# A change to a kernel

A Trainium2 kernel in raw Bass for eight cores. Each change is traced through the code before it is run; then its result is given, and at the end why.

## The inputs

From the reference program:

~~~python
kernel_name = 'mk_seq_preln_d1_jaxref_1024_6e90f3'
~~~

The reference program's inputs, by name, type and shape, before any split over the cores:

~~~text
L0_attn_x: float32 [8, 2048, 1024]
L0_attn_ln_gamma: float32 [1024]
L0_attn_ln_beta: float32 [1024]
L0_attn_light_qkv_w: float32 [1024, 1536]
L0_attn_light_out_w: float32 [512, 1024]
L0_attn_q_route_tok: float32 [1024]
L0_attn_kv_route_tok: float32 [1024]
L0_attn_heavy_gamma: float32 [1024]
L0_attn_heavy_q_w: float32 [1024, 512]
L0_attn_heavy_kv_w: float32 [8, 128, 1024]
L0_attn_heavy_null_kv: float32 [2, 8, 64]
L0_attn_heavy_out_w: float32 [512, 1024]
L0_attn_null_q_token: float32 [1024]
L0_ffn_Wg: float32 [8, 1024]
L0_ffn_W1: float32 [8, 2048, 1024]
L0_ffn_b1: float32 [8, 2048]
L0_ffn_A1: float32 [8, 16, 1024]
L0_ffn_B1: float32 [8, 2048, 16]
L0_ffn_W2: float32 [8, 1024, 2048]
L0_ffn_b2: float32 [8, 1024]
L0_ffn_A2: float32 [8, 16, 2048]
L0_ffn_B2: float32 [8, 1024, 16]
L0_ffn_W3: float32 [8, 2048, 1024]
L0_ffn_b3: float32 [8, 2048]
L0_ffn_A3: float32 [8, 16, 1024]
L0_ffn_B3: float32 [8, 2048, 16]
~~~

## The kernel

This version passes the check below. Parts that the changes do not touch are left out, as marked.

~~~python
import math
import numpy as np
import ml_dtypes
import concourse.bass as bass
import concourse.mybir as mybir
from concourse.bass_utils import run_bass_kernel_spmd
F32 = mybir.dt.float32
BF16 = mybir.dt.bfloat16
I32 = mybir.dt.int32
AF = mybir.ActivationFunctionType
ALU = mybir.AluOpType
AX = mybir.AxisListType
BF = ml_dtypes.bfloat16
# ... lines 14 to 19 stand in the diff
    pos = np.arange(2048, dtype=np.float64)[:, None] * invf[None]
    cs = np.concatenate([np.cos(pos), np.sin(pos)], axis=1).astype(np.float32)
    c["cs"] = np.ascontiguousarray(cs.reshape(16, 128, 64).transpose(1, 0, 2))
    i_idx = np.arange(128)[:, None]
    j_idx = np.arange(256)[None, :]
    ok = (j_idx - i_idx >= 0) & (j_idx - i_idx <= 128)
    m = [ok, ok & (j_idx >= 64), ok & (j_idx < 192)]
    m = [np.tile(np.where(v, 0.0, -1e30), (1, 2)) for v in m]
    c["maskb"] = np.ascontiguousarray(np.stack(m, 1).astype(BF))
    c["idbf"] = np.eye(128, dtype=BF)
    c["idf"] = np.eye(128, dtype=np.float32)
    c["ones_f"] = np.ones((128, 128), np.float32)
    c["im99"] = np.broadcast_to(np.arange(8, dtype=np.float32) - 99.0, (128, 8)).copy()
    c["tri"] = np.triu(np.ones((128, 128), np.float32), 1).astype(BF)
    c["ones_bb"] = np.ones((128, 128), BF)
    c["ebase"] = np.broadcast_to(np.arange(8, dtype=np.float32) * STR, (128, 8)).copy()
    c["epad"] = c["ebase"] + np.arange(128, dtype=np.float32)[:, None]
# ... lines 37 to 42 stand in the diff
    return c
def _host_layout(inputs):
    g = lambda k: np.ascontiguousarray(np.asarray(inputs[k], dtype=np.float32))
    L = {}
    x = np.asarray(inputs["L0_attn_x"], dtype=np.float32)
    L["_x"] = [np.ascontiguousarray(x[b]) for b in range(8)]
    L["wqkv"] = g("L0_attn_light_qkv_w")
    L["wlo"] = np.ascontiguousarray(
        g("L0_attn_light_out_w").reshape(2, 2, 2, 64, 1024).transpose(0, 2, 1, 3, 4)
        .reshape(512, 1024))
    L["whq"] = g("L0_attn_heavy_q_w")
    hkv = g("L0_attn_heavy_kv_w")
    L["wk_t"] = np.ascontiguousarray(hkv[:, 0:64, :].transpose(2, 0, 1).reshape(1024, 512))
    L["wv_t"] = np.ascontiguousarray(hkv[:, 64:128, :].transpose(2, 0, 1).reshape(1024, 512))
    L["whout"] = g("L0_attn_heavy_out_w")
    nkv = g("L0_attn_heavy_null_kv")
    nkb = np.zeros((128, 4, 8), np.float32)
    nvb = np.zeros((8, 512), np.float32)
    for h in range(8):
        nkb[64 * (h % 2):64 * (h % 2) + 64, h // 2, h] = nkv[0, h]
        nvb[h, 64 * h:64 * h + 64] = nkv[1, h]
    L["nkb"] = nkb
    L["nvb"] = nvb
    L["gb"] = np.ascontiguousarray(np.concatenate(
        [g("L0_attn_ln_gamma").reshape(8, 128).T, g("L0_attn_ln_beta").reshape(8, 128).T,
         g("L0_attn_heavy_gamma").reshape(8, 128).T], axis=1))
    L["nullq_row"] = np.ascontiguousarray(g("L0_attn_null_q_token").reshape(1, 1024))
    L["toks"] = np.ascontiguousarray(np.broadcast_to(
        np.concatenate([g("L0_attn_q_route_tok"), g("L0_attn_kv_route_tok")])[None],
        (128, 2048)))
    w1, w3, w2 = g("L0_ffn_W1"), g("L0_ffn_W3"), g("L0_ffn_W2")
    w13 = np.stack([w1, w3], 1).reshape(8, 2, 8, 2, 128, 8, 128)
    L["w13h"] = np.ascontiguousarray(w13.transpose(0, 2, 6, 3, 1, 5, 4)).reshape(8, 8, 128, 4096)
    L["w2h"] = np.ascontiguousarray(
        w2.transpose(0, 2, 1).reshape(8, 4, 4, 128, 1024).transpose(0, 1, 3, 2, 4))
    a13 = np.zeros((8, 128, 8, 64), np.float32)
    a13[..., 0:16] = g("L0_ffn_A1").transpose(0, 2, 1).reshape(8, 8, 128, 16).transpose(0, 2, 1, 3)
    a13[..., 32:48] = g("L0_ffn_A3").transpose(0, 2, 1).reshape(8, 8, 128, 16).transpose(0, 2, 1, 3)
    L["a13"] = a13
    L["b13"] = np.ascontiguousarray(np.stack(
        [g("L0_ffn_B1").transpose(0, 2, 1), g("L0_ffn_B3").transpose(0, 2, 1)], 1))
    L["a2h"] = np.ascontiguousarray(
        g("L0_ffn_A2").transpose(0, 2, 1).reshape(8, 16, 128, 16).transpose(0, 2, 1, 3))
    L["b2t"] = np.ascontiguousarray(g("L0_ffn_B2").transpose(0, 2, 1))
    bia = np.zeros((24, 2048), np.float32)
    bia[0:8] = g("L0_ffn_b1")
    bia[8:16] = g("L0_ffn_b3")
    bia[16:24, 0:1024] = g("L0_ffn_b2")
    L["bias"] = bia
    L["wgp"] = np.ascontiguousarray(g("L0_ffn_Wg").T.reshape(8, 128, 8).transpose(1, 0, 2))
    return L
class Prog:
    def __init__(self, nc):
        self.nc = nc
        self.q = {e: [] for e in ENGS}
        self.h = {e: nc.alloc_semaphore("e_" + e) for e in ENGS[:4]}
        self.n = dict.fromkeys(ENGS, 0)
        self.d = {}
    def do(self, eng, emit, *waits):
        self.n[eng] += 1
        self.q[eng].append((waits, emit, self.h[eng], 1))
        return (self.h[eng], self.n[eng])
    def dma(self, eng, name, emit, *waits):
        if name not in self.d:
            self.d[name] = [self.nc.alloc_semaphore("d_" + name), 0]
        d = self.d[name]
        d[1] += 16
        self.q[eng].append((waits, emit, d[0], 16))
        return (d[0], d[1])
    def part(self, eng, emit, *waits):
        self.q[eng].append((waits, emit, None, 0))
    def run(self, name, tails):
        with self.nc.Block(name) as blk:
            for e in ENGS:
                def body(E, ops=self.q[e], tail=tails[e]):
                    seen = {}
                    for waits, emit, h, k in ops:
                        for w in waits:
                            if w is not None and seen.get(id(w[0]), 0) < w[1]:
                                E.wait_ge(*w)
                                seen[id(w[0])] = w[1]
                        if h is None:
                            emit(E)
                        else:
                            emit(E).then_inc(h, k)
                    tail(E)
                getattr(blk, e)(body)
def build():
    nc = bass.Bass("TRN2", target_bir_lowering=False)
    dr = {}
    for nm, shp, dt in [
            ("x", (2048, 1024), F32),
            ("wqkv", (1024, 1536), F32), ("wlo", (512, 1024), F32),
            ("whq", (1024, 512), F32), ("wk_t", (1024, 512), F32),
            ("wv_t", (1024, 512), F32), ("whout", (512, 1024), F32),
            ("nkb", (128, 4, 8), F32), ("nvb", (8, 512), F32), ("gb", (128, 24), F32),
            ("nullq_row", (1, 1024), F32), ("toks", (128, 2048), F32),
            ("w13h", (8, 8, 128, 4096), F32), ("w2h", (8, 4, 128, 4, 1024), F32),
            ("a13", (8, 128, 8, 64), F32), ("b13", (8, 2, 16, 2048), F32),
            ("a2h", (8, 128, 16, 16), F32),
            ("b2t", (8, 16, 1024), F32), ("bias", (24, 2048), F32),
# ... lines 144 to 150 stand in the diff
            ("idf", (128, 128), F32), ("ones_f", (128, 128), F32)]:
        dr[nm] = nc.dram_tensor(nm, list(shp), dt, kind="ExternalInput").ap()
    out_d = nc.dram_tensor("out", [2176, 1024], F32, kind="ExternalOutput").ap()
    xg = nc.dram_tensor("xg", [8 * STR, 528], I32, kind="Internal").ap()
    bsp = nc.dram_tensor("bsp", [24, 3, 2048], BF16, kind="Internal").ap()
    xq = nc.dram_tensor("xq", [2048, RW], F32, kind="Internal").ap()
    xk = nc.dram_tensor("xk", [2048, RW], F32, kind="Internal").ap()
    hrow = nc.dram_tensor("hrow", [1025, 1024], F32, kind="Internal").ap()
    BASE = (nc.sbuf_base + 31) & ~31
    P = Prog(nc)
    def sat(name, shape, dt, a):
        n = 1
        for v in shape[1:]:
            n *= v
        assert a + n * (2 if dt == BF16 else 4) <= 212_800, name
        return nc.alloc_sbuf_tensor_at(name, list(shape), dt, offset=BASE + a)
    class Region:
        def __init__(self, a, end):
            self.a, self.end = a, end
        def __call__(self, name, shape, dt):
            t = sat(name, shape, dt, self.a)
            n = 1
            for v in shape[1:]:
                n *= v
            self.a += (n * (2 if dt == BF16 else 4) + 31) & ~31
            assert self.a <= self.end, (name, self.a, self.end)
            return t
    pall = nc.alloc_psum_tensor("pall", [128, 4096], F32)
    def bank(i, n=1):
        return pall[:, 512 * i:512 * (i + n)]
    lightT = sat("lightT", [128, 4, 2048], BF16, 0)
    rowsF = sat("rowsF", [128, 16, RW], F32, 16384)
    xT = sat("xT", [128, 8, STR], BF16, 65536)
    wqkv = sat("wqkv", [128, 8, 1536], BF16, 100352)
    lq = sat("lq", [128, 4, 2048], BF16, 124928)
    lk = sat("lk", [128, 4, STR], BF16, 141312)
    lv = sat("lv", [128, 17, 512], BF16, 158720)
    xr = [sat(f"xr{i}", [128, 1024], F32, a) for i, a in enumerate(
        [176128, 180224, 184320, 188416, 0, 4096, 8192, 12288])]
    junk_s = sat("junk_s", [128, 1024], F32, 192512)
    toks = sat("toks", [128, 2, 1024], F32, 196608)
    R = Region(204800, 212_800)
    idf = R("idf", [128, 128], F32)
    idbf = R("idbf", [128, 128], BF16)
    maskb = R("maskb", [128, 3, 512], BF16)
    gb = R("gb", [128, 24], F32)
    trib = R("trib", [128, 128], BF16)
    onb = R("onb", [128, 128], BF16)
    ones_f = R("ones_f", [128, 128], F32)
    tokf = R("tokf", [128, 2, 16], F32)
    nkb = R("nkb", [128, 4, 8], BF16)
    nvb = R("nvb", [8, 512], BF16)
    zlr = R("zlr", [1, 640], BF16)
    hidx = R("hidx", [128, 16], I32)
    Q = Region(186368, 188416)
    MV = sat("MV", [128, 16, 2], F32, 61696)
    Z = Region(61696 + 128, 65536)
    s_rc = Z("s_rc", [128, 2, 16], F32)
    bst = [Z(f"bst{i}", [128, 12], F32) for i in range(4)]
    nmean = [Z(f"nmean{i}", [128, 4], F32) for i in range(2)]
    v3 = [Z(f"v3{i}", [128, 3, 4], F32) for i in range(2)]
    l3 = [Z(f"l3{i}", [128, 3, 4], F32) for i in range(2)]
    r3 = [Z(f"r3{i}", [128, 3, 4], F32) for i in range(2)]
    nb2 = [Z(f"nb2{i}", [128, 4], F32) for i in range(2)]
    h1 = [Z(f"h1{i}", [128, 4], F32) for i in range(2)]
    h2 = [Z(f"h2{i}", [128, 4], F32) for i in range(2)]
    smx = Z("smx", [128, 2], F32)
    smT = Z("smT", [2, 4], F32)
    na = Z("na", [128, 2], F32)
    mk = Z("mk", [128, 2], F32)
    mc = Z("mc", [128, 2], F32)
    ngm = Z("ngm", [128, 2], F32)
    psm = Z("psm", [128, 2], F32)
    lnS = Z("lnS", [128, 2], F32)
    u_rc = Z("u_rc", [128, 2, 16], F32)
    e_rc = Z("e_rc", [128, 2, 16], F32)
    n_rc = Z("n_rc", [128, 2, 16], F32)
    zb = Z("zb", [128, 2, 16], F32)
    lb = Z("lb", [128, 2, 16], F32)
    eqb = Z("eqb", [128, 2, 16], BF16)
    lbb = Z("lbb", [128, 2, 16], BF16)
    selb = Z("selb", [128, 2, 16], BF16)
    sel = Z("sel", [128, 2, 16], F32)
    pw = Z("pw", [128, 2, 16], F32)
# ... lines 235 to 241 stand in the diff
    flag = Z("flag", [128, 1], I32)
    posi = Z("posi", [128, 2, 16], I32)
    xld = {}
    def xload(c, *waits):
        xld[c] = P.dma("sync", f"xr{c % 8}", lambda E: E.dma_start(
            xr[c % 8][:, :], dr["x"][128 * c:128 * c + 128, :]), *waits)
    for c in range(8):
        xload(c)
    cst = {}
    for t, nm in [(idbf, "idbf"), (gb, "gb"), (toks, "toks"), (idf, "idf")]:
        d = dr[nm]
        if nm == "toks":
            d = d.rearrange("p (r f) -> p r f", r=2)
        cst[nm] = P.dma("scalar", "c_" + nm, lambda E, t=t, d=d: E.dma_start(t[...], d))
    for t, nm in [(maskb, "maskb"), (trib, "tri"), (onb, "ones_bb"), (ones_f, "ones_f")]:
        cst[nm] = P.dma("scalar", "c_more", lambda E, t=t, nm=nm: E.dma_start(t[...], dr[nm]))
# ... lines 258 to 263 stand in the diff
    pz = P.do("gpsimd", lambda E: E.memset(xT[:, :, STR - 64:STR], 0.0))
    wl = {}
    for i, nm in enumerate("qkv"):
        wl[nm] = P.dma("gpsimd", "w" + nm, lambda E, i=i: E.dma_start(
            wqkv[:, :, 512 * i:512 * i + 512],
            dr["wqkv"][:, 512 * i:512 * i + 512].rearrange("(c p) f -> p c f", p=128)), xld[2])
    nl = P.dma("gpsimd", "nl", lambda E: E.dma_start(nkb[...], dr["nkb"]))
    nl = P.dma("gpsimd", "nl", lambda E: E.dma_start(nvb[...], dr["nvb"]))
    pzl = P.do("gpsimd", lambda E: E.memset(zlr[:, :], 0.0))
    pzr = P.do("gpsimd", lambda E: E.memset(rowsF[:, :, 576:RW], 0.0))
    kz = P.do("gpsimd", lambda E: E.memset(lk[:, :, 0:64], 0.0))
    kz = P.do("gpsimd", lambda E: E.memset(lk[:, :, STR - 64:STR], 0.0))
    V = lambda fn, *w: P.do("vector", fn, *w)
    A = lambda fn, *w: P.do("scalar", fn, *w)
    T = lambda fn, *w: P.do("tensor", fn, *w)
    G = lambda fn, *w: P.do("gpsimd", fn, *w)
    xn_t, sc_t, ev_t, st_t = {}, {}, {}, {}
    pTA = bank(0, 4).bitcast(BF16).rearrange("p (d t) -> p d t", d=8)
    EPS = 1e-5
    def moments(q):
        b = q % 2
        ag = None
        for c in range(4 * q, 4 * q + 4):
            for n in range(2):
                a = V(lambda E, c=c, n=n: E.bn_stats(
                    bst[c % 4][:, 6 * n:6 * n + 6], xr[c % 8][:, 512 * n:512 * n + 512]), xld[c],
                    ag if n == 0 else None)
            ag = V(lambda E, c=c: E.bn_aggr(MV[:, c, :], bst[c % 4][:, :]), a)
        mean, var = MV[:, 4 * q:4 * q + 4, 0], MV[:, 4 * q:4 * q + 4, 1]
        V(lambda E: E.tensor_scalar(v3[b][:, 0, :], var, EPS, None, ALU.add), ag,
          st_t.get(("h", q - 2)))
        V(lambda E: E.tensor_scalar(v3[b][:, 1, :], var, 1.0 + EPS, EPS * EPS, ALU.mult,
                                    ALU.add))
        a = V(lambda E: E.tensor_scalar(v3[b][:, 2, :], var, 1e-30, None, ALU.max))
        st_t["m", q] = V(lambda E: E.tensor_scalar(nmean[b][:, :], mean, -1.0, None, ALU.mult))
        a = A(lambda E: E.activation(l3[b][...], v3[b][...], AF.Ln), a)
        st_t["l", q] = A(lambda E: E.activation(r3[b][...], l3[b][...], AF.Exp, scale=-0.5), a)
    def roots(q):
        b = q % 2
        a = V(lambda E: E.tensor_tensor(l3[b][...], r3[b][...], r3[b][...], ALU.mult),
              st_t["l", q])
        a = V(lambda E: E.tensor_tensor(l3[b][...], l3[b][...], v3[b][...], ALU.mult), a)
        a = V(lambda E: E.tensor_scalar(l3[b][...], l3[b][...], -0.5, 1.5, ALU.mult, ALU.add), a)
        r = V(lambda E: E.tensor_tensor(r3[b][...], r3[b][...], l3[b][...], ALU.mult), a)
        st_t["r", q] = V(lambda E: E.tensor_tensor(nb2[b][:, :], nmean[b][:, :], r3[b][:, 1, :],
                                                   ALU.mult), r, st_t["m", q],
                         xn_t.get(4 * q - 5))
        a = V(lambda E: E.tensor_tensor(v3[b][...], v3[b][...], r3[b][...], ALU.mult), r)
        V(lambda E: E.tensor_tensor(h1[b][:, :], v3[b][:, 1, :], r3[b][:, 0, :], ALU.mult), a)
        a = V(lambda E: E.tensor_tensor(h2[b][:, :], v3[b][:, 0, :], r3[b][:, 2, :], ALU.mult), a)
        st_t["h", q] = V(lambda E: E.scalar_tensor_tensor(
            rowsF[:, 4 * q:4 * q + 4, 576], h2[b][:, :], 32e12, h1[b][:, :], ALU.min, ALU.mult),
            a, csl, pzr)
    def tile(c):
        q, i = divmod(c, 4)
        b = q % 2
        xn_t[c] = A(lambda E: E.activation(rowsF[:, c, 0:512].bitcast(BF16), xr[c % 8][:, :],
                                           AF.Identity, bias=nb2[b][:, i:i + 1],
                                           scale=r3[b][:, 1, i:i + 1]), st_t["r", q])
        for r in range(2):
            sc_t[c] = V(lambda E, r=r: E.scalar_tensor_tensor(
                junk_s[:, :], xr[c % 8][:, :], nmean[b][:, i:i + 1], toks[:, r, :], ALU.add,
                ALU.mult, accum_out=s_rc[:, r, c:c + 1]), cst["toks"], sc_t.get("last"),
                st_t["m", q])
            sc_t["last"] = sc_t[c]
        if c + 8 < 16:
            xload(c + 8, xn_t[c], sc_t[c])
        if i == 3:
            sc_t["q"] = V(lambda E: E.tensor_tensor(
                s_rc[:, :, 4 * q:4 * q + 4], s_rc[:, :, 4 * q:4 * q + 4],
                r3[b][:, 0, :].unsqueeze(1).to_broadcast([128, 2, 4]), ALU.mult), sc_t[c],
                st_t["r", q])
        def tr(E):
            for d in range(8):
                ins = E.transpose(pTA[:, d, 128 * i:128 * i + 128],
                                  rowsF[:, c, 64 * d:64 * d + 64].bitcast(BF16), idbf[:, :])
            return ins
        T(tr, xn_t[c], cst["idbf"], ev_t.get((q - 1, 7)))
    def evict(gq):
        tt = (P.h["tensor"], P.n["tensor"])
        for d in range(8):
            ev_t[gq, d] = A(lambda E, d=d: E.activation(
                xT[:, d, 64 + 512 * gq:64 + 512 * gq + 512], pTA[:, d, :], AF.Identity,
                bias=gb[:, 8 + d:9 + d], scale=gb[:, d:d + 1]), tt, cst["gb"])
# ... lines 348 to 362 left out
            dst, src, sc = lv[:, j, :], po, 1.0
            w.append(pz)
            w.append(ev_t[gq, 7])
        else:
            o = 0 if what == "q" else 512
            def f(E):
                for d in range(8):
                    ins = E.matmul(po, wqkv[:, d, o + 128 * j:o + 128 * j + 128],
                                   xT[:, d, 64 + 512 * gq:64 + 512 * gq + 512],
                                   start=(d == 0), stop=(d == 7))
                return ins
            if what == "q":
                dst, src, sc = lq[:, j, 512 * gq:512 * gq + 512], po, 0.125
            else:
                dst, src, sc = lk[:, j, 64 + 512 * gq:64 + 512 * gq + 512], po, 1.0
            w += [ev_t[gq, 7]]
        m = T(f, *w)
        if flip:
            rfree[b] = A(lambda E: E.activation(dst, src, AF.Copy, scale=sc), m)
        else:
            rfree[b] = V(lambda E: E.tensor_scalar(dst, src, sc, None, ALU.mult), m)
        (v_t if what == "v" else qk_t)[what, j, gq] = rfree[b]
        return rfree[b]
    RPS = bank(7)
    b7 = [None]
    def T7(fn, *w):
        return T(fn, b7[0], *w)
    def R7(eng, fn, *w):
        b7[0] = P.do(eng, fn, *w)
        return b7[0]
    steps = []
    def bc2(t):
        return t.unsqueeze(2).to_broadcast([128, 2, 16])
    logk = math.log(1152.0)
    rt = {}
    def r_max():
        a = V(lambda E: E.tensor_reduce(smx[:, :], s_rc[...], axis=AX.X, op=ALU.max), sc_t["q"])
        a = T7(lambda E: E.transpose(RPS[0:2, 0:128], smx[:, :], idf[:, :]), a, cst["idf"])
        a = R7("vector", lambda E: E.tensor_reduce(smT[:, 2:3], RPS[0:2, 0:128], axis=AX.X,
                                                   op=ALU.max), a)
        a = V(lambda E: E.tensor_scalar(smT[:, 0:2], idf[0:2, 0:2], smT[:, 2:3], None,
                                        ALU.mult), a)
        a = T7(lambda E: E.matmul(RPS[:, 128:130], ones_f[0:2, :], smT[:, 0:2],
                                  start=True, stop=True), a, more)
        a = R7("vector", lambda E: E.tensor_copy(smx[:, :], RPS[:, 128:130]), a)
        rt["na"] = V(lambda E: E.memset(na[:, :], -4.0 * (logk - math.log(2048.0))), a)
    def r_a(cur):
        inv = 1.0 / cur
        a = V(lambda E: E.tensor_tensor(mc[:, :], smx[:, :], na[:, :], ALU.min), rt["na"])
        b = V(lambda E: E.tensor_tensor(u_rc[...], s_rc[...], bc2(na[:, :]), ALU.min))
        a = V(lambda E: E.tensor_scalar(ngm[:, :], mc[:, :], -inv, None, ALU.mult), a)
        k = V(lambda E: E.tensor_scalar(mk[:, :], mc[:, :], -cur * logk, None, ALU.add), a)
        for r in range(2):
            e = A(lambda E, r=r: E.activation(e_rc[:, r, :], u_rc[:, r, :], AF.Exp,
                                              bias=ngm[:, r:r + 1], scale=inv,
                                              accum_out=psm[:, r:r + 1]), k)
        rt["e"] = e
    def r_b(cur):
        a = T7(lambda E: E.matmul(RPS[:, 256:258], ones_f[:, :], psm[:, :], start=True,
                                  stop=True), rt["e"])
        a = R7("scalar", lambda E: E.activation(lnS[:, :], RPS[:, 256:258], AF.Ln), a)
        rt["na"] = V(lambda E: E.scalar_tensor_tensor(na[:, :], lnS[:, :], cur, mk[:, :],
                                                      ALU.mult, ALU.add), a)
    cur = 4.0
    steps += [r_max]
    for it in range(19):
        cur = max(cur * 0.7, 0.03)
        steps += [lambda c=cur: r_a(c), lambda c=cur: r_b(c)]
    def count(src, tok):
        a = V(lambda E: E.tensor_reduce(okf[:, :], src, axis=AX.X, op=ALU.add), tok)
        a = T7(lambda E: E.matmul(RPS[:, 264:266], ones_f[:, :], okf[:, :], start=True,
                                  stop=True), a)
        return R7("vector", lambda E: E.tensor_copy(cnts[:, :], RPS[:, 264:266]), a)
    def r_key():
        a = V(lambda E: E.tensor_tensor(n_rc[...], bc2(na[:, :]), s_rc[...], ALU.subtract),
              rt["na"])
        a = V(lambda E: E.tensor_scalar(n_rc[...], n_rc[...], 0.0, None, ALU.max), a)
        a = V(lambda E: E.tensor_scalar(zb[...], n_rc[...], 0.0, None, ALU.is_equal), a)
        rt["c"] = count(zb[...], a)
    def r_thr():
# ... lines 443 to 450 stand in the diff
                n = [0]
                def op(ins):
# ... lines 453 to 476 stand in the diff
        T(bisect_t, fl)
        tf = bc2(thr[:, :].bitcast(F32))
        b = V(lambda E: E.tensor_tensor(lb[...], n_rc[...], tf, ALU.is_lt), a)
        rt["eq"] = V(lambda E: E.tensor_tensor(eqb[...], n_rc[...], tf, ALU.is_equal), a)
        rt["c"] = count(lb[...], b)
    def prefix(dst, src, tok):
        def f(E):
            E.matmul(dst[:, :, :], trib[:, :], src[...], start=True, stop=False,
                     skip_group_check=True)
            for c in range(15):
                ins = E.matmul(dst[:, :, c + 1:16], onb[:, :],
                               src[:, :, c].unsqueeze(2).to_broadcast([128, 2, 15 - c]),
                               start=False, stop=(c == 14), skip_group_check=True)
            return ins
        a = T7(f, tok, more)
        return R7("vector", lambda E: E.tensor_copy(pf[...], dst), a)
    PFA = RPS[:, 272:304].rearrange("p (r c) -> p r c", r=2)
    PFB = RPS[:, 304:336].rearrange("p (r c) -> p r c", r=2)
    def r_need():
        rt["p"] = prefix(PFA, eqb, rt["eq"])
        a = V(lambda E: E.tensor_scalar(need[:, :], cnts[:, :], -1.0, 1024.0, ALU.mult,
                                        ALU.add), rt["c"])
        a = V(lambda E: E.tensor_tensor(pw[...], pf[...], bc2(need[:, :]), ALU.is_lt), a, rt["p"])
        a = V(lambda E: E.tensor_tensor(pw[...], pw[...], eqb[...], ALU.mult), a)
        a = V(lambda E: E.tensor_tensor(sel[...], pw[...], lb[...], ALU.add), a)
        rt["sel"] = V(lambda E: E.tensor_copy(selb[...], sel[...]), a)
        rt["p"] = prefix(PFB, selb, rt["sel"])
    def r_pos():
        a = V(lambda E: E.scalar_tensor_tensor(pw[...], pf[...], -1.0, tokf[...], ALU.mult, ALU.add),
              rt["p"])
        a = V(lambda E: E.tensor_scalar(pw[...], pw[...], 1024.0, None, ALU.add), a)
        b = V(lambda E: E.tensor_tensor(u_rc[...], pf[...], pw[...], ALU.subtract), a)
        b = V(lambda E: E.tensor_tensor(u_rc[...], u_rc[...], sel[...], ALU.mult), b)
        rt["pos"] = V(lambda E: E.tensor_tensor(posi[...], u_rc[...], pw[...], ALU.add), b)
        b = V(lambda E: E.tensor_scalar(e_rc[:, 0, :], pf[:, 0, :], -1024.0, None, ALU.add))
        b = V(lambda E: E.tensor_tensor(e_rc[:, 0, :], e_rc[:, 0, :], sel[:, 0, :], ALU.mult), b)
        rt["hx"] = V(lambda E: E.tensor_scalar(hidx[:, :], e_rc[:, 0, :], 1024.0, None,
                                               ALU.add), b)
    steps += [r_key, r_thr, r_need, r_pos]
    done = [0]
    def feed(n=1):
        for _ in range(n):
            if done[0] < len(steps):
                steps[done[0]]()
                done[0] += 1
    todo = []
    def some(n):
        for _ in range(n):
            if todo:
                proj(*todo.pop(0))
    moments(0)
    roots(0)
    for q in range(4):
        for c in range(4 * q, 4 * q + 4):
            if q < 3 and c % 4 == 2:
                moments(q + 1)
            tile(c)
            some(2)
        if q < 3:
            roots(q + 1)
        evict(q)
        some(99)
        for j in range(4):
            for what in "qk":
                todo.append((q, what, j, True))
            todo.append((q, "v", 4 * q + j, q < 3))
    todo.append((3, "v", 16, False))
    while todo:
        some(1)
        feed(1)
    lp = [sat(f"lp{i}", [128, 1024], BF16, a) for i, a in enumerate([176128, 178176, 202752])]
    lpt = [sat(f"lpt{i}", [128, 8, 128], BF16, 180224 + 2048 * i) for i in range(2)]
    lo = [sat(f"lo{i}", [128, 512], BF16, 184320 + 1024 * i) for i in range(2)]
    lsm = [Q(f"lsm{i}", [128, 16], F32) for i in range(4)]
    lgq = (P.h["tensor"], P.n["tensor"])
    allq = [(P.h["scalar"], P.n["scalar"]), (P.h["vector"], P.n["vector"])]
    hw = {}
    hwt = [sat(f"hw{i}", [128, 8, 512], BF16, 65536 + 8192 * i) for i in range(3)]
    for i, nm in enumerate(["wk_t", "wv_t", "whq"]):
        hw[nm] = P.dma("gpsimd", "h" + nm, lambda E, i=i, nm=nm: E.dma_start(
            hwt[i][...], dr[nm].rearrange("(c p) f -> p c f", p=128)), lgq)
    wlo = sat("wlo", [128, 4, 1024], BF16, 114688)
    wlol = P.dma("gpsimd", "wlo", lambda E: E.dma_start(
        wlo[...], dr["wlo"].rearrange("(c p) f -> p c f", p=128)), lgq)
    for i, nm in enumerate(["wk_t", "wv_t", "whq"]):
        for d in range(8):
            hw[nm] = G(lambda E, i=i, d=d: E.tensor_scalar(
                hwt[i][:, d, :], hwt[i][:, d, :], gb[:, 16 + d:17 + d], None, ALU.mult), hw[nm],
                cst["gb"])
# ... lines 566 to 569 left out
    POT = RPS[:, 0:256].bitcast(BF16).rearrange("p (j q) -> p j q", j=4)
    L = {k: {} for k in ("s", "m", "e", "t", "c", "a", "o", "ot", "ev")}
    def l_scores(k):
# ... lines 573 to 589 left out
        L["m"][k] = V(lambda E: E.tensor_reduce(
            nm[:, 0:4], sp.rearrange("p (h j) -> p h j", h=4), axis=AX.X, op=ALU.max,
# ... lines 592 to 606 left out
    def l_av(k):
# ... lines 608 to 620 left out
        L["o"][k] = V(lambda E: E.tensor_tensor(
            lo[i % 2][:, 256 * g:256 * g + 256].rearrange("p (h d) -> p h d", h=4),
            PO[:, 256 * g:256 * g + 256].rearrange("p (h d) -> p h d", h=4),
            nm[:, 8:12].unsqueeze(2).to_broadcast([128, 4, 64]), ALU.mult), r, L["a"][k],
# ... lines 625 to 645 left out
    for c in range(16):
        for r, dst in enumerate([xk, xq]):
            sct = P.dma("gpsimd", f"sc{r}", lambda E, c=c, r=r, dst=dst: E.indirect_dma_start(
                out=dst, out_offset=bass.IndirectOffsetOnAxis(
                    ap=posi[:, 1 - r, c:c + 1], axis=0),
# ... lines 651 to 664 left out
    X = {k: {} for k in ("ld", "t", "c", "p", "a", "b", "q", "qt", "ev", "v")}
# ... lines 666 to 668 left out
    def h_load(u):
        isq, j = divmod(u, 8)
        src = xq if isq else xk
        X["ld"][u] = P.dma("sync", f"xrow{u % 3}", lambda E: E.dma_start(
            xrow[u % 3][:, :], src[128 * j:128 * j + 128, :]), scq if isq else sck,
            X["q"].get(u - 3), X["t"].get(u - 3), X["v"].get(u - 3))
    def h_turn(u):
# ... lines 676 to 681 left out
        X["t"][u] = T(f, X["ld"][u], X["c"].get(u - 2), L["c"][31])
        X["c"][u] = A(lambda E: E.copy(xcT[u % 2][...], pt), X["t"][u], X["p"].get(u - 2))
    def h_mm(u, w):
# ... lines 685 to 691 left out
        return b, T(f, X["c"][u], prf[b], w[1])
    def h_proj(u):
        isq, j = divmod(u, 8)
        b, m = h_mm(u, (hwt[2], hw["whq"]) if isq else (hwt[0], hw["wk_t"]))
        X["p"][u] = m
        row = xrow[u % 3]
        ps = bank(b).rearrange("p (h s d) -> p h s d", h=8, s=2)
        cos = row[:, 512:544].unsqueeze(1).to_broadcast([128, 8, 32])
        sin = row[:, 544:576].unsqueeze(1).to_broadcast([128, 8, 32])
        hs = row[:, 576:577]
        if isq:
            s = V(lambda E: E.tensor_scalar(hsq[u % 2][:, :], row[:, 576:577], 0.125, None,
                                            ALU.mult), X["ld"][u])
# ... lines 705 to 707 left out
        for i in range(2):
            V(lambda E, i=i: E.scalar_tensor_tensor(ra[:, :, i, :], ps[:, :, i, :], hs, cos,
                                                    ALU.mult, ALU.mult),
              m, s, X["ld"][u], X["q"].get(u - 1))
# ... lines 712 to 716 left out
        V(lambda E: E.tensor_tensor(qv[:, :, 0, :], ra[:, :, 0, :], rb[:, :, 0, :],
                                    ALU.subtract), prf[b], X["qt"].get(u - 2))
        X["q"][u] = V(lambda E: E.tensor_tensor(qv[:, :, 1, :], ra[:, :, 1, :], rb[:, :, 1, :],
                                                ALU.add))
        if not isq:
            b, m = h_mm(u, (hwt[1], hw["wv_t"]))
            X["p"][u] = m
            X["v"][u] = prf[b] = A(lambda E, b=b: E.activation(
                hv[:, j, :], bank(b), AF.Copy, scale=row[:, 576:577]), m, X["ld"][u], scq)
    def h_back(u):
# ... lines 727 to 735 left out
        X["qt"][u] = T(f, X["q"][u], X["ev"].get(u - 1), L["o"][31])
        X["ev"][u] = A(lambda E: E.copy(dst, po), X["qt"][u], scq)
# ... lines 738 to 751 left out
    t = P.dma("sync", "c_bias", lambda E: E.dma_start(bia[:, :], dr["bias"]), L["s"][31])
    for i in range(3):
        t = G(lambda E, i=i: E.tensor_copy(bh[i][:, :], bia[:, :]), t)
        bspd = P.dma("sync", "bsp", lambda E, i=i: E.dma_start(bsp[:, i, :], bh[i][:, :]), t)
# ... lines 756 to 759 left out
    whol = P.dma("gpsimd", "who", lambda E: E.dma_start(
        whout[...], dr["whout"].rearrange("(c p) f -> p c f", p=128)), hend)
# ... lines 762 to 775 left out
    def m_scores(k):
# ... lines 777 to 779 left out
        if h == 0:
# ... lines 781 to 785 left out
            m = T7(f, *([X["ev"][15], X["ev"][7], nl] if q == 0 else []))
# ... lines 787 to 797 left out
        M["s"][k] = T(f, S2f[b], *([(P.h["vector"], H["v0"]), X["v"][7]] if k < 2 else []))
        a = V(lambda E: E.tensor_reduce(sm[:, 8 + h:9 + h], sp, axis=AX.X, op=ALU.max,
# ... lines 800 to 807 left out
    def m_null(q):
# ... lines 809 to 813 left out
        a = V(lambda E: E.tensor_tensor(sm[:, 48:56], sm[:, 40:48], sm[:, 24:32], ALU.add),
# ... lines 815 to 821 left out
    def m_turn(k):
# ... lines 823 to 827 left out
        M["t"][k] = T(f, M["e"][k], M["c"].get(k - 2), X["c"][15] if k < 2 else None)
# ... lines 829 to 833 left out
    def m_av(k):
# ... lines 835 to 844 left out
        M["a"][k] = T(f, M["c"][k], M["o"].get(q - 1) if h == 0 else None,
                      pzl, X["ev"][15])
        if h == 7:
# ... lines 848 to 850 left out
            M["o"][q] = V(lambda E: E.tensor_tensor(
                lo[q % 2][:, :].rearrange("p (h d) -> p h d", h=8),
                PO.rearrange("p (h d) -> p h d", h=8),
                sm[:, 56:64].unsqueeze(2).to_broadcast([128, 8, 64]), ALU.mult),
# ... lines 855 to 864 left out
    def m_rows(q):
# ... lines 866 to 880 left out
        M["st"][q] = P.dma("sync", f"hst{q % 3}", lambda E: E.dma_start(
# ... lines 882 to 899 left out
    rows = sat("rows", [128, 16, 528], I32, 16384)
# ... lines 901 to 906 left out
    yst = [sat(f"yst{i}", [128, 1024], F32, a) for i, a in enumerate([55296, 59392, 184320])]
    w13 = [sat(f"w13_{i}", [128, 2, 2, 8, 128], BF16, a) for i, a in enumerate(
        [65536 + 8192 * j for j in range(6)] + [196608, 147456])]
    w2s = sat("w2s", [128, 16, 1024], BF16, 114688)
    xst = sat("xst", [128, 5, 512], I32, 155648)
# ... lines 912 to 916 left out
    xst9 = F("xst9", [128, 512], I32)
# ... lines 918 to 922 left out
    meta = [F(f"meta{i}", [128, 9, 9], I32) for i in range(2)]
    meta9 = F("meta9", [128, 9], I32)
    ntile = F("ntile", [128, 8], I32)
    idx = F("idx", [128, 2, 16], I32)
    pidx = F("pidx", [128, 8], I32)
# ... lines 928 to 951 left out
    gtk = GA("gtk", [128, 16], I32)
    im99 = GA("im99", [128, 8], F32)
    zrow = GA("zrow", [128, 528], I32)
# ... lines 955 to 963 left out
    def load_small(E, e):
        b = b123s[e % 2]
        E.dma_start(a13s[e % 2][...], dr["a13"][e]).then_inc(sA[e % 2], 16)
        for i in range(2):
            E.dma_start(b[32 * i:32 * i + 16, :], dr["b13"][e, i]).then_inc(sB[e % 2], 16)
            E.dma_start(b[32 * i + 16:32 * i + 19, :], bsp[8 * i + e]).then_inc(sB[e % 2], 16)
        E.dma_start(b[64:80, 0:1024], dr["b2t"][e]).then_inc(sB[e % 2], 16)
        E.dma_start(b[80:83, 0:1024], bsp[16 + e, :, 0:1024]).then_inc(sB[e % 2], 16)
        E.dma_start(a2s[e % 2][...], dr["a2h"][e]).then_inc(sB[e % 2], 16)
    def load_pair(E, e, p):
        E.dma_start(w13[p][...].rearrange("p a b c f -> p (a b c f)"),
                    dr["w13h"][e, p]).then_inc(sP[p], 16)
    def load_down(E, e):
        for i in range(4):
            E.dma_start(w2s[:, 4 * i:4 * i + 4, :], dr["w2h"][e, i]).then_inc(sW2, 16)
# ... lines 979 to 981 left out
    P.part("gpsimd", first_weights, hend, X["ev"][15], X["q"][15], X["v"][7], X["qt"][15])
    P.part("gpsimd", lambda E: load_small(E, 0), bspd)
    sdg = {}
    for t, d in [(wgs[...], dr["wgp"]), (ebas[:, :], dr["ebase"]), (run8[:, :], dr["ebase"]),
                 (tcm[:, :], dr["tcmp"]), (pcol[:, :], dr["epad"]),
                 (gtk[:, :], dr["tokid"]), (im99[:, :], dr["im99"])]:
        gc = P.dma("sync", "c_gate", lambda E, t=t, d=d: E.dma_start(t, d), *mend)
    zz = V(lambda E: E.memset(zrow[:, :].bitcast(F32), 0.0), *mend)
    zp = P.dma("sync", "c_pad", lambda E: E.dma_start(zrow[:, 520:521], dr["padid"]), zz)
# ... lines 991 to 994 left out
    def wgsum(E):
        for d in range(8):
            ins = E.matmul(PWG, ones_f[:, :], wgs[:, d, :], start=(d == 0), stop=(d == 7))
# ... lines 998 to 1002 left out
    def e_load(c):
        k = c % 3
        W["ld"][c] = P.dma("sync", f"xt{k}", lambda E: E.dma_start(
            xtk[k][:, :], dr["x"][128 * c:128 * c + 128, :]), W["x1"].get(c - 3), bspd,
                           *mend)
        W["g"][c] = P.dma("gpsimd", f"hg{k}", lambda E: E.indirect_dma_start(
            out=xtk[k][:, :], out_offset=None, in_=hrow,
            in_offset=bass.IndirectOffsetOnAxis(ap=hidx[:, c:c + 1], axis=0),
            compute_op=ALU.add), W["ld"][c], rt["hx"], *hdone)
    def e_proj(c):
        py = PY[c % 2]
# ... lines 1014 to 1023 left out
        W["x1"][c] = V(lambda E: E.scalar_tensor_tensor(
            x1r[k][:, :], py, 1.0, xtk[k][:, :], ALU.mult, ALU.add), m, W["g"][c],
            W["st"].get(c - 3), W["t"].get(c - 3), W["xl"].get(c - 3))
        W["st"][c] = P.dma("sync", f"so{k}", lambda E: E.dma_start(
# ... lines 1028 to 1033 left out
        a = V(lambda E: E.tensor_scalar(rst[:, c:c + 1], gmv[:, c, 1:2], 1e-5, None, ALU.add), a)
# ... lines 1035 to 1061 left out
    def bce(col):
        return col.unsqueeze(2).to_broadcast([128, 4, 8])
    def bcc(row):
        return row.unsqueeze(1).to_broadcast([128, 4, 8])
# ... lines 1066 to 1073 left out
    def gating(g):
# ... lines 1075 to 1081 left out
        C(lambda E: E.tensor_reduce(mx, lg[...], axis=AX.X, op=ALU.max))
        a = C(lambda E: E.tensor_tensor(lg[...], lg[...], bce(mx), ALU.subtract))
        a = A(lambda E: E.activation(pr[...], lg[...], AF.Exp), a)
        C(lambda E: E.tensor_reduce(sme, pr[...], axis=AX.X, op=ALU.add), a)
        C(lambda E: E.reciprocal(sme, sme))
        C(lambda E: E.tensor_tensor(pr[...], pr[...], bce(sme), ALU.mult))
        def top(src, m, oh):
            C(lambda E: E.tensor_reduce(m, src[...], axis=AX.X, op=ALU.max))
            C(lambda E: E.tensor_tensor(t1[...], src[...], bce(m), ALU.is_equal))
            C(lambda E: E.tensor_tensor(t1[...], t1[...], bcc(im99[:, :]), ALU.mult))
            C(lambda E: E.tensor_reduce(mx, t1[...], axis=AX.X, op=ALU.min))
            C(lambda E: E.tensor_tensor(oh[...], bcc(im99[:, :]), bce(mx), ALU.is_equal))
        top(pr, m1, oh1)
        C(lambda E: E.scalar_tensor_tensor(t2[...], oh1[...], -2.0, pr[...], ALU.mult, ALU.add))
        top(t2, m2, oh2)
        b = C(lambda E: E.tensor_tensor(gsel[...], oh1[...], oh2[...], ALU.add), gat["run"])
        def prefix2(E):
            E.matmul(PPX[:, 0:4, :], trib[:, :], gsel[...], start=True, stop=False,
                     skip_group_check=True)
            for c in range(4):
                ins = E.matmul(PPX[:, c + 1:5, :], onb[:, :],
                               gsel[:, c, :].unsqueeze(1).to_broadcast([128, 4 - c, 8]),
# ... lines 1104 to 1107 left out
        C(lambda E: E.tensor_tensor(t1[...], oh1[...], oh2[...], ALU.add))
        C(lambda E: E.tensor_tensor(t1[...], t1[...], pr[...], ALU.mult))
        C(lambda E: E.tensor_tensor(mx, m1, m2, ALU.add))
        C(lambda E: E.reciprocal(mx, mx))
        C(lambda E: E.tensor_tensor(rowsf[:, cs, 512:520], t1[...], bce(mx), ALU.mult))
        C(lambda E: E.tensor_tensor(t1[...], ppx[:, 0:4, :], bcc(run8[:, :]), ALU.add), p)
        C(lambda E: E.tensor_tensor(t2[...], t1[...], oh1[...], ALU.mult))
        C(lambda E: E.tensor_reduce(s1, t2[...], axis=AX.X, op=ALU.add))
        C(lambda E: E.tensor_tensor(t2[...], t1[...], oh2[...], ALU.mult))
        C(lambda E: E.tensor_reduce(s2, t2[...], axis=AX.X, op=ALU.add))
        C(lambda E: E.tensor_copy(idx[:, 0, cs], s1))
        ix = C(lambda E: E.tensor_copy(idx[:, 1, cs], s2))
        gat["run"] = C(lambda E: E.tensor_tensor(run8[:, :], run8[:, :], ppx[:, 4, :], ALU.add))
        for c in range(4 * g, 4 * g + 4):
            for k in range(2):
                gat["sct"] = P.dma("gpsimd", "sct", lambda E, c=c, k=k: E.indirect_dma_start(
                    out=xg, out_offset=bass.IndirectOffsetOnAxis(
                        ap=idx[:, k, c:c + 1], axis=0),
# ... lines 1126 to 1143 left out
    px = C(lambda E: E.tensor_tensor(pidx[:, :], cnt[:, :], pcol[:, :], ALU.add))
    C(lambda E: E.tensor_tensor(cmpt[...], cnt[:, :].unsqueeze(2).to_broadcast([128, 8, 32]),
                                tcm[:, :].unsqueeze(1).to_broadcast([128, 8, 32]), ALU.is_gt))
    C(lambda E: E.tensor_reduce(cnt[:, :], cmpt[...], axis=AX.X, op=ALU.add))
    nt_t = C(lambda E: E.tensor_copy(ntile[:, :], cnt[:, :]))
    for e in range(8):
        gat["sct"] = P.dma("gpsimd", "sct", lambda E, e=e: E.indirect_dma_start(
            out=xg, out_offset=bass.IndirectOffsetOnAxis(ap=pidx[:, e:e + 1], axis=0),
# ... lines 1152 to 1297 left out
    def rare_pool(E, e, m):
        def body(r):
# ... lines 1300 to 1307 left out
            E.indirect_dma_start(
                out=out_d, out_offset=bass.IndirectOffsetOnAxis(ap=meta9[:, 8:9], axis=0),
                in_=yst[0][:, :], in_offset=None, compute_op=ALU.add).then_inc(sRs[e], 16)
# ... lines 1311 to 1329 left out
    def turns(v, c):
        ch = chunks(v)
        end = ch[c][0] + ch[c][1]
        return [t for t, (o, _) in enumerate(tiles(v)) if o < end and o >= (
# ... lines 1334 to 1411 left out
    def up_pe(E, e, v):
        ch = chunks(v)
        nk = len(ch)
        for hc in range(16):
            if hc == 0:
                E.wait_ge(sB[e % 2], 112 * (e // 2 + 1))
            for c, (o, w) in enumerate(ch):
# ... lines 1419 to 1466 left out
    def down_pe(E, e, v, soon):
# ... lines 1468 to 1472 left out
        for t, (o, w) in enumerate(tl):
# ... lines 1474 to 1491 left out
    def down_act(E, e, v, soon):
        E.wait_ge(sM[e], 16)
        tl = tiles(v)
        for t, (o, w) in enumerate(tl):
# ... lines 1496 to 1502 left out
    def down_dve(E, e, v, soon):
# ... lines 1504 to 1507 left out
        for t, (o, w) in enumerate(tl):
# ... lines 1509 to 1515 left out
    def stretches(g, E, nts, none, body, rare):
        n = [0]
        def choose(e, locs=()):
            for i, u in enumerate(VS):
# ... lines 1520 to 1576 left out
    def pool_prog(E):
# ... lines 1578 to 1589 left out
        def body(e, u, soon):
# ... lines 1591 to 1604 left out
            for t, (o, w) in enumerate(tiles(u)):
                E.wait_ge(aY, CAP * e + t + 1)
                E.wait_ge(dY, CAP * e + t + 1)
                E.indirect_dma_start(
                    out=out_d, out_offset=bass.IndirectOffsetOnAxis(
                        ap=meta[e % 2][0:w, t, 8:9], axis=0),
                    in_=yst[t % 3][0:w, :], in_offset=None,
                    compute_op=ALU.add).then_inc(sS[e][t % 3], 16)
# ... lines 1613 to 1650 left out
def kernel(**inputs):
# ... lines 1652 to 1657 left out
    static = {k: np.ascontiguousarray(v) for k, v in L.items()}
    for k, v in CON.items():
        static[k] = np.ascontiguousarray(v)
# ... lines 1661 to 1666 left out
    out = np.stack([np.ascontiguousarray(np.asarray(r["out"])[0:2048])
                    for r in res.results])
    return out
~~~

## The check

Each version is built for the chip and then run in the instruction-level simulator with its race detector on. The run must end, and the outputs must be finite and agree with the reference within bounds. A version can fail by a data race, a semaphore race, a deadlock, NaN or inf, wrong values, a read of memory that it has not written, or a refusal by the build. The simulator fills memory that was never written with NaN and refuses most reads of bytes that still belong to an earlier tile.

## Change 1, to the kernel above

~~~diff
--- before.py
+++ after.py
@@ -14,6 +14,7 @@
 ENGS = ("tensor", "vector", "scalar", "gpsimd", "sync")
 STR = 2176
 RW = 580
+DIGITS = [28, 24, 20, 16, 12, 8, 4, 0]
 def _host_constants():
     c = {}
     invf = 1.0 / 10000.0 ** (np.arange(0, 64, 2, dtype=np.float64) / 64)
@@ -37,6 +38,9 @@
     c["tcmp"] = np.broadcast_to(np.arange(32, dtype=np.float32) * 64.0, (128, 32)).copy()
     c["tcmp"][:, 0] = -1.0
     tok = np.arange(16)[None, :] * 128 + np.arange(128)[:, None]
+    dig = np.arange(1, 16, dtype=np.int64)[None, :] << np.array(DIGITS)[:, None]
+    dig[0, 7:] = 0x7F7FFFFF
+    c["dig"] = np.ascontiguousarray(np.broadcast_to(dig.astype(np.int32), (128, 8, 15)))
     c["tokid"] = tok.astype(np.int32)
     c["tokf"] = np.tile(tok.astype(np.float32), (1, 2))
     c["padid"] = (2048 + np.arange(128)[:, None]).astype(np.int32)
@@ -144,7 +148,7 @@
             ("wgp", (128, 8, 8), F32), ("tri", (128, 128), BF16),
             ("ones_bb", (128, 128), BF16), ("ebase", (128, 8), F32),
             ("epad", (128, 8), F32), ("tcmp", (128, 32), F32),
-            ("tokid", (128, 16), I32), ("tokf", (128, 32), F32),
+            ("tokid", (128, 16), I32), ("dig", (128, 8, 15), I32), ("tokf", (128, 32), F32),
             ("padid", (128, 1), I32),
             ("cs", (128, 16, 64), F32), ("maskb", (128, 3, 512), BF16),
             ("im99", (128, 8), F32), ("idbf", (128, 128), BF16),
@@ -235,7 +239,10 @@
     cnts = Z("cnts", [128, 2], F32)
     pf = Z("pf", [128, 2, 16], F32)
     thr = Z("thr", [128, 2], I32)
-    cand = Z("cand", [128, 2], I32)
+    cand = Z("cand", [128, 2, 15], I32)
+    cge = sat("cge", [128, 2, 15, 16], BF16, 196608)
+    ckf = Z("ckf", [128, 2, 15], F32)
+    dig = Z("dig", [128, 8, 15], I32)
     okf = Z("okf", [128, 2], F32)
     oki = Z("oki", [128, 2], I32)
     need = Z("need", [128, 2], F32)
@@ -258,6 +265,7 @@
     cst["tokf"] = P.dma("scalar", "c_more", lambda E: E.dma_start(
         tokf[...], dr["tokf"].rearrange("p (r c) -> p r c", r=2)))
     more = cst["tokf"]
+    cst["dig"] = P.dma("scalar", "c_dig", lambda E: E.dma_start(dig[...], dr["dig"]))
     csl = P.dma("scalar", "c_cs", lambda E: E.dma_start(rowsF[:, :, 512:576], dr["cs"]))
     hn = P.dma("scalar", "hn", lambda E: E.dma_start(hrow[1024:1025, :], dr["nullq_row"]))
     pz = P.do("gpsimd", lambda E: E.memset(xT[:, :, 0:64], 0.0))
@@ -443,8 +451,9 @@
         a = V(lambda E: E.memset(thr[:, :], 0), rt["c"])
         a = V(lambda E: E.tensor_reduce(need[:, 0:1], cnts[:, :], axis=AX.X, op=ALU.min), a)
         a = V(lambda E: E.tensor_scalar(need[:, 1:2], need[:, 0:1], 1024.0, None, ALU.is_lt), a)
-        fl = V(lambda E: E.tensor_copy(flag[:, :], need[:, 1:2]), a)
+        fl = V(lambda E: E.tensor_copy(flag[:, :], need[:, 1:2]), a, cst["dig"])
         bis = [nc.alloc_semaphore("bis_v"), nc.alloc_semaphore("bis_t")]
+        CPS = RPS[:, 272:302].rearrange("p (r j) -> p r j", r=2)
         def bisect_v(E):
             v = E.value_load(flag[0:1, 0:1])
             with E.If(v > 0):
@@ -453,24 +462,29 @@
                     ins.then_inc(bis[0], 1)
                     n[0] += 1
                     E.wait_ge(bis[0], n[0])
-                for k in range(31):
-                    bit = 30 - k
-                    op(E.tensor_scalar(cand[:, :], thr[:, :], 1 << bit, None, ALU.bitwise_or))
-                    op(E.tensor_tensor(lb[...], n_rc[...], bc2(cand[:, :].bitcast(F32)),
-                                       ALU.is_lt))
-                    op(E.tensor_reduce(okf[:, :], lb[...], axis=AX.X, op=ALU.add))
+                for k, bit in enumerate(DIGITS):
+                    op(E.tensor_tensor(cand[...], thr[:, :].unsqueeze(2).to_broadcast([128, 2, 15]),
+                                       dig[:, k, :].unsqueeze(1).to_broadcast([128, 2, 15]),
+                                       ALU.bitwise_or))
+                    op(E.tensor_tensor(
+                        cge[...], n_rc[...].unsqueeze(2).to_broadcast([128, 2, 15, 16]),
+                        cand[...].bitcast(F32).unsqueeze(3).to_broadcast([128, 2, 15, 16]),
+                        ALU.is_ge))
+                    op(E.tensor_reduce(ckf[...], cge[...], axis=AX.X, op=ALU.add))
                     E.wait_ge(bis[1], k + 1)
-                    op(E.tensor_scalar(okf[:, :], RPS[:, 264:266], 1024.0, float(1 << bit),
-                                       ALU.is_lt, ALU.mult))
+                    op(E.tensor_scalar(ckf[...], CPS, 1024.0, float(1 << bit),
+                                       ALU.is_gt, ALU.mult))
+                    op(E.tensor_reduce(okf[:, :], ckf[...], axis=AX.X, op=ALU.add))
                     op(E.tensor_copy(oki[:, :], okf[:, :]))
                     op(E.tensor_tensor(thr[:, :], thr[:, :], oki[:, :], ALU.bitwise_or))
             return E.nop()
         def bisect_t(E):
             v = E.value_load(flag[0:1, 0:1])
             with E.If(v > 0):
-                for k in range(31):
-                    E.wait_ge(bis[0], 6 * k + 3)
-                    E.matmul(RPS[:, 264:266], ones_f[:, :], okf[:, :], start=True,
+                for k in range(len(DIGITS)):
+                    E.wait_ge(bis[0], 7 * k + 3)
+                    E.matmul(RPS[:, 272:302], ones_f[:, :],
+                             ckf[...].rearrange("p r j -> p (r j)"), start=True,
                              stop=True).then_inc(bis[1], 1)
             return E.nop()
         a = R7("vector", bisect_v, fl)
~~~

### Trace

**Step 1. The diff, hunk by hunk.**
- H1: constant `DIGITS = [28, 24, ..., 0]`, eight entries.
- H2: host table `dig`, shape (128, 8, 15), int32: `j << bit` for j = 1..15; `dig[0, 7:]` set to 0x7F7FFFFF.
- H3: DRAM input `dig` (128, 8, 15) I32.
- H4: `cand` grows to [128, 2, 15] I32; new `ckf` and `dig` in region `Z`; new `cge` [128, 2, 15, 16] BF16 by `sat` at 196608.
- H5: DMA of `dig` on the scalar queue, semaphore `c_dig`.
- H6: `fl` also waits on `cst["dig"]`; view `CPS = RPS[:, 272:302]`, bank 7.
- H7: `bisect_v` runs 8 trips of 7 ops instead of 31 of 6; `bisect_t` waits `7 * k + 3` and writes `RPS[:, 272:302]` from `ckf`.

**Step 2. Space in `Z` (61824 to 65536, 3712 bytes), each rounded to 32.**
- `s_rc` 128; `bst` 4×64 = 256; `nmean` 64; `v3`, `l3`, `r3` 6×64 = 384; `nb2`, `h1`, `h2` 192. Sum 1024.
- `smx` to `lnS`, eight tiles of 32: 256. Sum 1280.
- `u_rc`, `e_rc`, `n_rc`, `zb`, `lb`: 640. Sum 1920.
- `eqb`, `lbb`, `selb` 192; `sel`, `pw` 256. Sum 2368.
- `cnts` 32, `pf` 128, `thr` 32. Sum 2560.
- `cand` 120→128, `ckf` 128, `dig` 480. Sum 3296.
- `okf`, `oki`, `need`, `flag` 128; `posi` 128. Sum 3552.

3552 ≤ 3712, so the `Region` assert holds.

**Step 3. Who else owns the bytes of `cge`?** `cge` covers 196608 to 197568 (480 × 2 bytes). `toks` covers 196608 to 204800. Other tensors in that range: `lp2` at 202752 (clear of `cge`) and `w13_6` at 196608.
- Is `toks` still read when `cge` is first written? The readers are the `scalar_tensor_tensor` ops in `tile`, chained by `sc_t.get("last")`. `sc_t["q"]` waits on `sc_t[c]` with c = 15; `r_max` waits on `sc_t["q"]`; the chain through `rt["na"]`, `r_key`, `rt["c"]` and `fl` follows, and `bisect_v` waits on `fl`. All `toks` reads are complete by then.
- Read before write under the new name? The `is_ge` op writes all of `cge[...]`, and `op` waits on `bis[0]` before the reduce reads it.
- Can the `w13_6` load overtake `cge`? `first_weights` waits on `X["q"][15]`, a vector token downstream of the scatters that use `posi`; `rt["pos"]` derives from `rt["p"]`, `rt["eq"]` and the token of `bisect_v`, whose every op is waited on inside the block. The body of `first_weights` is left out; its printed waits order it behind the last `cge` access.

**Step 4. `dig` load.** It has its own semaphore `c_dig`, one DMA, target 16. It is placed after `more = cst["tokf"]` and does not alter the `c_more` count. The vector engine waits on it at `fl`, before the first read in `bisect_v`. Closed.

**Step 5. Semaphores `bis`.** Ops per trip: or, `is_ge`, reduce into `ckf`, `tensor_scalar`, reduce into `okf`, copy, or: seven increments.
- k = 0: `bis[0]` reaches 3 after the `ckf` reduce; the tensor engine waits 3, the matmul raises `bis[1]` to 1; the vector engine waits 1, then runs to 7.
- k = 3: third op is 24 = 7·3+3; `bis[1]` reaches 4.
- k = 7: 52 = 7·7+3; `bis[1]` reaches 8; `bis[0]` ends at 56.

Can a later increment meet the tensor wait? The vector engine cannot produce 7k+4 before `bis[1] ≥ k+1`, which needs that matmul. Each wait is met by one increment only, and both sides skip together on the same `flag`. No cycle exists.

**Step 6. `ckf` and bank 7.** `ckf` is written (op 3), read by the matmul, then overwritten by op 4. Op 4 stands behind `E.wait_ge(bis[1], k + 1)`, and the increment is attached to the matmul itself, which the Trainium skill, page "PSUM — Partial Sum Buffer", states fires on completion. The next matmul rewrites 272:302 only after `bis[0] ≥ 7(k+1)+3`, past op 7k+4 that read `CPS`. The first matmul follows `fl`, which follows the `R7` copy in `count`. After the loop, `count(lb...)` uses `T7`, waiting on `b7[0]`, which ends up behind the token of `bisect_v`; `prefix(PFA...)` writes 272:304 through `T7` with `start=True` over the whole `dst`, so the leftover counts are overwritten. The use of bank 7 through `POT` is unchanged in its ordering, and the lines that write and read it are left out.

**Step 7. Operand legality.** The matmul output is 30 fp32 columns within one bank, fp32 operands as before. `tensor_scalar` takes one PSUM input. The `is_ge` operands have a partition dim and three free dims (2, 15, 16), all starting at partition 0, so the quadrant hang rule is not touched. `cge` holds 0 or 1 in bf16; the reduce accumulates into F32 `ckf`, exact to 16. The `bitwise_or` on `cand` is I32 throughout, the same form as the `thr`/`oki` op.

**Step 8. Is the old condition kept?** Old: accept a candidate when count(n < cand) < 1024. New: accept when count(n ≥ cand) > 1024. Each r holds 128 × 16 = 2048 values, and count(≥) = 2048 − count(<), so count(≥) > 1024 ⇔ count(<) < 1024. Identical.

For non-negative floats the bit pattern is monotone, so the accepted j form a prefix 1..m, and op 5 sums m × 2^bit, the digit. The lower bits of `thr` are zero at each trip, so the or is an add.

**Step 9. Range of values.**
- k = 0: j = 1..7 gives 0x10000000..0x70000000, all finite. Indices 7..14 would set the sign bit; they are replaced by 0x7F7FFFFF, the largest finite float. No `n_rc` reaches it, so m ≤ 7 and 7·2^28 fits int32. The int64 table converts without overflow after the replacement.
- k = 1: NaN patterns need a top nibble of 7 with j = 15. `n_rc` is a moderate score difference, so the top digit is at most 4 (0x50000000 is about 8.6e9) and candidates reach at most 0x4F000000. Finite.
- If the threshold is 0, low trips compare against denormals; the old loop did so for bits below 23, and with `flag` set at least one r has a nonzero threshold. For the other r, count(n ≥ denormal) is the count of nonzero values, at most 1024, so m = 0.
- k = 7: bit 0, sum ≤ 15. All sums m·2^bit are exact in fp32 and convert exactly into `oki`.

`lb` is no longer written in the loop; the line `b = V(... lb[...], n_rc[...], tf, ALU.is_lt), a)` writes it before `count` reads it.

**Step 10. Weighing.** No fault follows from the printed lines: space fits by 160 bytes, the semaphore counts match on every trip, and the radix-16 search returns the same threshold as the bitwise one. The riskiest new access is the write of `cge` over the bytes of `toks`, closed by `sc_t["q"]` in `r_max` and the chain to `fl`; next is the overwrite of `ckf`, closed by `E.wait_ge(bis[1], k + 1)`. The forecast is a pass.

Verdict before the run: it passes the check (chance of passing: 85 in 100).

### Result

The version passed the check. It also gave the right result on a Trainium2 chip.

## Why change 1 passed

A near version produced NaN or inf:

~~~text
NonfiniteError: cand_113 has 32768 nonfinite elements, 53.333333333333336%
~~~

From that version to this one:

~~~diff
--- before.py
+++ after.py
@@ -40,5 +40,5 @@
     tok = np.arange(16)[None, :] * 128 + np.arange(128)[:, None]
     dig = np.arange(1, 16, dtype=np.int64)[None, :] << np.array(DIGITS)[:, None]
-    dig[0, 7:] = 0x7F800000
+    dig[0, 7:] = 0x7F7FFFFF
     c["dig"] = np.ascontiguousarray(np.broadcast_to(dig.astype(np.int32), (128, 8, 15)))
     c["tokid"] = tok.astype(np.int32)
~~~

The weakest place is the top digit. At `bit = 28` only j = 1..7 give a non-negative pattern; j = 8..15 would set the sign bit, so eight table entries need a filler that no `n_rc` value reaches. The line `dig[0, 7:] = 0x7F7FFFFF` supplies the largest finite float: `is_ge` gives 0, the count stays below 1024, and the digit is at most 7.

The near version used `0x7F800000`, the pattern of +inf. On trip k = 0 `thr` is 0 from its `memset`, so the `bitwise_or` copies the row into `cand`, which is then read through `cand[...].bitcast(F32)`. Eight of 15 candidates are infinite: 8/15 = 53.33 %. The broadcast operand [128, 2, 15, 16] has 61440 elements, and 128 × 2 × 8 × 16 = 32768, the count in the message. The instruction is likely the `is_ge` op; the message names only `cand_113`.

The deciding rule comes from the message and the check: a nonfinite float operand on the way fails, even when it feeds only a comparison. Arithmetically `n >= inf` is false and would give the same digit; no chip run of the near version is shown. The passing version was also right on the chip.

The trace in hindsight. The forecast was right. Step 9 decided it: it checked that indices 7..14 are replaced by 0x7F7FFFFF and that candidates stay finite at k = 0 and k = 1. One clause of step 9 is false: at k = 1 a top nibble of 7 with j = 15 gives 0x7F000000, which is finite (2^127); an inf or NaN pattern could first arise at k = 2, with `thr` at 0x7F000000 and j of 8 or more. The bound on the top digit keeps that case out as well, so the forecast is not affected. Step 10 ranked the `cge`/`toks` overlap and the `ckf` overwrite as riskiest; the near version broke at the filler value instead. Step 3 rested on the left-out body of `first_weights`, step 6 on left-out lines for `POT` (the token of `bisect_v` is printed, in `a = R7("vector", bisect_v, fl)`), and step 9 on a guess about the size of `n_rc`. The pass settles the `Z` total of 3552 of 3712 bytes, the `bis` counts, operand legality, and these orderings for the simulator's race detector.

To carry over. When a search builds integer candidates by `bitwise_or` and compares them through `bitcast(F32)`, decode every table entry and filler as a float, above all in the top digit: a sentinel of 0x7F800000 is inf and fails the finite check, while 0x7F7FFFFF bounds the search and stays finite.
